# A change to a kernel

A Trainium2 kernel in raw Bass. Each change is traced through the code before it is run; then its result is given, and at the end why.

## The inputs

From the reference program:

~~~python
kernel_name = 'mk_sandwich_d1_jaxref_r4_185ccd'
_drawn_inputs = setup_inputs
def setup_inputs(seed: int=0):
    np.random.seed(seed)
    _w = jnp.asarray
    def _L0_attn_setup():
        import jax, jax.numpy as jnp
        import numpy as np
        EMBED = 1024
        HEADS = 16
        HEAD_DIM = EMBED // HEADS
        ROT = 64
        B, S = (1, 512)
        MASK_VAL = -1000000000.0
        def _rotate_every_two(x):
            r = jnp.stack((x[..., 1::2], x[..., ::2]), axis=-1)
            return r.reshape(x.shape)
        def _fixed_pos_embedding(seq_len, rot_dim):
            inv_freq = 1.0 / 10000.0 ** (jnp.arange(0, rot_dim, 2, dtype=jnp.float32) / rot_dim)
            t = jnp.arange(seq_len, dtype=jnp.float32)
            sinusoid = jnp.einsum('i,j->ij', t, inv_freq)
            return (jnp.sin(sinusoid), jnp.cos(sinusoid))
        def _apply_rotary(x, sin, cos):
            sin = jnp.repeat(sin[None, :, None, :], 2, axis=3)
            cos = jnp.repeat(cos[None, :, None, :], 2, axis=3)
            return x * cos + _rotate_every_two(x) * sin
        key = jax.random.key(seed)
        ks = jax.random.split(key, 5)
        sc = 0.02
        return {'hidden_states': jax.random.normal(ks[0], (B, S, EMBED), jnp.float32), 'Wq': jax.random.normal(ks[1], (EMBED, EMBED), jnp.float32) * sc, 'Wk': jax.random.normal(ks[2], (EMBED, EMBED), jnp.float32) * sc, 'Wv': jax.random.normal(ks[3], (EMBED, EMBED), jnp.float32) * sc, 'Wo': jax.random.normal(ks[4], (EMBED, EMBED), jnp.float32) * sc}
    _L0_attn_in = _L0_attn_setup()
    def _L0_ffn_setup():
        import jax, jax.numpy as jnp
        import numpy as np
        ALPHA = 32
        R = 16
        SCALING = ALPHA / R
        key = jax.random.key(seed)
        k1, k2, k3, k4 = jax.random.split(key, 4)
        B_, S, D = (4, 512, 1024)
        H, r, O = (8, R, 1024)
        x = jax.random.normal(k1, (B_, S, D), dtype=jnp.float32)
        A = jax.random.normal(k2, (H, r, D), dtype=jnp.float32) * 0.02
        Bm = jax.random.normal(k3, (H, O, r), dtype=jnp.float32) * 0.02
        Wr = jax.random.normal(k4, (H, D), dtype=jnp.float32) * 0.02
        br = jnp.zeros((H,), dtype=jnp.float32)
        return {'x': x, 'A': A, 'B': Bm, 'Wr': Wr, 'br': br}
    _L0_ffn_in = _L0_ffn_setup()
    _d = {'L0_attn_hidden_states': _L0_attn_in['hidden_states'], 'L0_attn_Wq': _L0_attn_in['Wq'], 'L0_attn_Wk': _L0_attn_in['Wk'], 'L0_attn_Wv': _L0_attn_in['Wv'], 'L0_attn_Wo': _L0_attn_in['Wo'], 'L0_ffn_A': _L0_ffn_in['A'], 'L0_ffn_B': _L0_ffn_in['B'], 'L0_ffn_Wr': _L0_ffn_in['Wr'], 'L0_ffn_br': _L0_ffn_in['br']}
    _x0 = _d['L0_attn_hidden_states']
    _d['L0_attn_hidden_states'] = jax.random.normal(jax.random.fold_in(jax.random.key(seed), 1), (4, 512, 1024), dtype=_x0.dtype)
    del _x0
    return _d
def setup_inputs(seed=0):
    import zlib
    import numpy as np
    out = dict(_drawn_inputs(seed))
    spreads = {'L0_ffn_br': (0.0, 0.1)}
    factors = {}
    for name, (base, spread) in spreads.items():
        noise = np.random.default_rng([zlib.crc32(name.encode()), seed]).standard_normal(out[name].shape)
        drawn = base * np.exp(spread * noise) if base else spread * noise
        out[name] = jnp.asarray(drawn.astype(out[name].dtype))
    for name, factor in factors.items():
        out[name] = (out[name] * factor).astype(out[name].dtype)
    return out
~~~

## The kernel

This version passes the check below. Parts that the changes do not touch are left out, as marked.

~~~python
from contextlib import ExitStack
import concourse.bass as bass
from concourse import mybir
F32 = mybir.dt.float32
F32R = mybir.dt.float32r
ALU = mybir.AluOpType
ACT = mybir.ActivationFunctionType
AX = mybir.AxisListType
P = 128
EMBED = 1024
SEQ = 512
BATCHES = 4
# ... lines 13 to 15 left out
KC = EMBED // P
PAIRS = HEADS // 2
# ... lines 18 to 20 left out
UNITS = PAIRS * BATCHES
# ... lines 22 to 24 left out
TILES = TOKENS // P
EXPERTS = 8
RANK = 16
HR = EXPERTS * RANK
LOGITS = EXPERTS
WLT = 384
LN_STEPS = 4
ARW = HR + LOGITS
# ... lines 33 to 49 left out
def sandwich_kernel(nc, x, wqkv, wo, ar, bt, br, cos, sin, scratch, out):
    with ExitStack() as ctx:
        def sb(stack, name, shape, dt=F32):
            return stack.enter_context(nc.sbuf_tensor(name, shape, dt))
        def sem(name):
            return ctx.enter_context(nc.semaphore(name))
        bank = [ctx.enter_context(nc.psum_tensor(f"bank{i}", [P, 512], F32)) for i in range(8)]
        grp_ps = bank[0:2]
        sc_ps = bank[2:4]
        pt_ps = bank[4:6]
        o_ps = bank[6]
# ... lines 61 to 67 stand in the diff
        big_lo = sb(ctx, "big_lo", [P, 8192], F32R)
        xT_hi = big_hi[:, :].rearrange("p (b c t) -> p b c t", b=2, c=KC)
        xT_lo = big_lo[:, :].rearrange("p (b c t) -> p b c t", b=2, c=KC)
        w_raw = sb(ctx, "w_raw", [P, 3, EMBED])
# ... lines 72 to 86 left out
        ident = sb(ctx, "ident", [P, P])
        stats = sb(ctx, "stats", [P, 2, 6])
        mv = sb(ctx, "mv", [P, 2])
        hv = sb(ctx, "hv", [P, 1])
        lnv = sb(ctx, "lnv", [P, 1])
        r0 = sb(ctx, "r0", [P, 1])
# ... lines 93 to 98 stand in the diff
        q_hl = sb(sB, "q_hl", [P, 2, 2, SEQ], F32R)
        k_hh = sb(sB, "k_hh", [P, 2, 2, SEQ], F32R)
        k_lo = sb(sB, "k_lo", [P, 2, 2, SEQ], F32R)
        w_sum = sb(sB, "w_sum", [P, EMBED])
# ... lines 103 to 116 left out
        hold_hi = xin[:, 1, :].rearrange("p (c t) -> p c t", c=KC)
        hold_lo = xn[:, 1, :].rearrange("p (c t) -> p c t", c=KC)
# ... lines 119 to 126 stand in the diff
        x1 = sb(sC, "x1", [P, 2, EMBED])
        x1_last = sb(sC, "x1_last", [P, EMBED])
        ar_raw = sb(sC, "ar_raw", [P, KC, ARW])
        br_sb = sb(sC, "br_sb", [P, ARW])
        ar_hl = sb(sC, "ar_hl", [P, KC, 2 * ARW], F32R)
        ar_hi = ar_hl[:, :, 0:ARW]
# ... lines 133 to 138 stand in the diff
        lexp = sb(sC, "lexp", [P, LOGITS])
        lsum = sb(sC, "lsum", [P, 1])
        linv = sb(sC, "linv", [P, 1])
        score = sb(sC, "score", [P, LOGITS])
        wlow = sb(sC, "wlow", [P, HR])
        wlT_hi = sb(sC, "wlT_hi", [P, P], F32R)
        wlT_lo = sb(sC, "wlT_lo", [P, P], F32R)
        res = sb(sC, "res", [P, 2, EMBED])
# ... lines 147 to 152 left out
        ln_stat = sem("ln_stat")
        ln_dve = sem("ln_dve")
        ln_act = sem("ln_act")
        normed = sem("normed")
# ... lines 157 to 160 left out
        v_hi_done = sem("v_hi_done")
        v_lo_done = sem("v_lo_done")
# ... lines 163 to 188 left out
        ffn_in = sem("ffn_in")
# ... lines 190 to 195 left out
        xres_in = [sem(f"xres_in{i}") for i in range(2)]
# ... lines 197 to 203 stand in the diff
        low_done = sem("low_done")
        soft_dve = sem("soft_dve")
        br_zeroed = sem("br_zeroed")
        soft_exp = sem("soft_exp")
        wlow_done = sem("wlow_done")
        wlt_done = sem("wlt_done")
        wlT_hi_done = sem("wlT_hi_done")
# ... lines 211 to 221 stand in the diff
        last_add = sem("last_add")
        out_out = [sem(f"out_out{i}") for i in range(2)]
# ... lines 224 to 226 left out
        def late(count, first):
            return not isinstance(count, int) or count >= first
# ... lines 229 to 246 left out
        def ahead_tile(u):
            return u + EARLY - 2
# ... lines 249 to 273 left out
        def final(t):
            return isinstance(t, int) and t == TILES - 1
# ... lines 276 to 282 stand in the diff
            return not isinstance(t, int) or 0 <= t < TILES
        def ln_first(t):
            return TILES + 3 * t - 1 if late(t, 2) else TILES + 2 * t
        def ln_second(t):
# ... lines 287 to 298 stand in the diff
                if not isinstance(n, int) or n >= EARLY:
                    sp.wait_ge(normed, n)
                elif n >= 4:
                    sp.wait_ge(normed, n - 3)
                dst, loaded, _ = x_buffer(n)
                sp.dma_start(dst, x[bass.ds(n * P, P), :]).then_inc(loaded, 16)
# ... lines 305 to 408 left out
            for h in range(2):
                sp.wait_ge(o_out[h], 16 * UNITS)
            def turn(t, i):
# ... lines 412 to 418 stand in the diff
                    sp.wait_ge(res_done, t - 1)
                    sp.dma_start(out[bass.ds((t - 2) * P, P), :], res[:, i, :]).then_inc(out_out[i], 16)
# ... lines 421 to 424 left out
            with sp.Fori(2, TILES - 4, 2) as t:
                turn(t, 0)
# ... lines 427 to 433 stand in the diff
            pool.memset(ident[:, :], 0.0).then_inc(consts, 1)
            pool.memset(mask[:, :], 0.0).then_inc(consts, 1)
            pool.wait_ge(consts, 2)
            pool.affine_select(out=ident[:, :], in_=ident[:, :], compare_op=ALU.not_equal, fill=1.0,
                               base=0, pattern=[[-1, P]], channel_multiplier=1).then_inc(consts, 1)
            diag = mask[:, SEQ - P:SEQ]
            pool.affine_select(out=diag, in_=diag, compare_op=ALU.is_ge, fill=MASKED,
                               base=0, pattern=[[-1, P]], channel_multiplier=1).then_inc(consts, 1)
# ... lines 442 to 492 left out
            def oT_low(t, i):
                pool.wait_ge(oT_hi_done, t + 1)
                pool.tensor_tensor(oT_lo[:, i, :, :], oT[:, i, :, :], oT_hi[:, i, :, :].bitcast(F32), ALU.subtract
# ... lines 496 to 508 stand in the diff
                turn(t, 0)
# ... lines 510 to 520 stand in the diff
                act.wait_ge(ln_dve, LN_STEPS * n + 1)
# ... lines 522 to 530 stand in the diff
                act.wait_ge(ln_dve, LN_STEPS * (n + 1))
                if isinstance(n, int) and 2 <= n < EARLY:
                    act.wait_ge(tr_done, x_fill((n - 2) // 4, 2 * ((n - 2) % 4) + 1) + 1)
                normal(xn[:, n % 2 if isinstance(n, int) and n < EARLY else 0, :], x_buffer(n)[0]).then_inc(normed, 1)
            def x_chunk(batch, c):
                act.wait_ge(tr_done, x_fill(batch, c) + 1)
                dst = xT_hi[:, batch % 2, 4 * (c % 2):4 * (c % 2) + 4, P * (c // 2):P * (c // 2) + P]
# ... lines 538 to 608 left out
            def slot(pair, b, half, ahead=False):
# ... lines 610 to 615 left out
                for s in range(STEPS):
# ... lines 617 to 652 left out
                    if isinstance(u, int) and u == UNITS + 1:
                        if s == 1:
                            oT_high(2, 0, 32)
# ... lines 656 to 679 stand in the diff
            def oT_high(t, i, count):
                act.wait_ge(oT_in[i], count)
                if late(t, 2):
                    act.wait_ge(y_done, t - 1)
                act.activation(oT_hi[:, i, :, :], oT[:, i, :, :], ACT.Copy).then_inc(oT_hi_done, 1)
# ... lines 685 to 709 left out
            def x2T_high(t, k):
                act.wait_ge(x2t_done, 2 * t + k + 1)
                if late(t, 1) and k == 0:
                    act.wait_ge(low_done, t)
                act.activation(x2T_hi[:, 4 * k:4 * k + 4, :], x2_bank(t, k)[:, :].rearrange("p (c t) -> p c t", c=4),
                               ACT.Copy).then_inc(x2T_hi_done, 1)
# ... lines 716 to 730 stand in the diff
                act.activation(lexp[:, :], low[:, HR:ARW], ACT.Exp, bias=lmax[:, 0:1],
                               accum_out=lsum[:, 0:1]).then_inc(soft_exp, 1)
            def wlT_high(t):
# ... lines 734 to 754 stand in the diff
                turn(t, 0)
                turn(t + 1, 1)
# ... lines 757 to 778 stand in the diff
            mixture(before, 0)
            ln_start(ln_third(last))
            mixture(last, 1)
            act.wait_ge(last_shift, 1)
            act.dma_start(out[last * P:TILES * P, half(1)], res[:, 1, half(1)]).then_inc(out_out[1], 16)
        @block.vector
        def _(dve):
# ... lines 786 to 815 stand in the diff
                ln_stats([tile[:, 0:512], tile[:, 512:1024]])
            def x_half(n, k):
                tile, loaded, count = x_buffer(n)
                dve.wait_ge(loaded, count)
                dve.bn_stats(stats[:, k, :], tile[:, 512 * k:512 * k + 512]).then_inc(ln_stat, 1)
# ... lines 821 to 885 left out
            def o_add(a, h):
# ... lines 887 to 889 left out
                dve.tensor_tensor(o_sum[:, h, :], o_ps[0:DH, :], o_low[:, :], ALU.add).then_inc(osum_done, 1)
            def first_slot():
# ... lines 892 to 901 stand in the diff
# ... lines 902 to 905 left out
            def slot(pair, b, half, ahead=False):
# ... lines 907 to 910 left out
                for s in range(STEPS):
# ... lines 912 to 933 left out
                    if real(u):
                        if s in (4, 5):
                            q_low(u, b, s - 4)
# ... lines 937 to 943 stand in the diff
                        if s == 1:
# ... lines 945 to 964 stand in the diff
                ln_variance(ln_first(t))
# ... lines 966 to 968 left out
            dve.tensor_reduce(sign[:, :], ident[:, 1:P:2], AX.X, ALU.add).then_inc(rope_set, 1)
            dve.wait_ge(rope_set, 1)
            dve.tensor_scalar(sign[:, :], sign[:, :], -2.0, 1.0, ALU.mult, ALU.add).then_inc(rope_set, 1)
            def next_variance(n):
                dve.wait_ge(ln_dve, LN_STEPS * n)
# ... lines 974 to 990 stand in the diff
            x_chunk(0, 4)
            x_half(4, 1)
# ... lines 993 to 1003 stand in the diff
                                     op0=ALU.mult, op1=ALU.add).then_inc(rope_set, 1)
            run_slots(dve, slot)
            def e_stats(t):
# ... lines 1007 to 1021 stand in the diff
                m = 5 * t
                dve.wait_ge(soft_exp, t + 1)
                dve.reciprocal(linv[:, :], lsum[:, :]).then_inc(soft_dve, 1)
                dve.wait_ge(soft_dve, m + 4)
                dve.tensor_scalar(score[:, :], lexp[:, :], linv[:, 0:1], SCORE_SCALE, ALU.mult, ALU.mult
                                  ).then_inc(soft_dve, 1)
                dve.wait_ge(soft_dve, m + 5)
                if late(t, 1):
                    dve.wait_ge(wlt_done, t)
                dve.tensor_tensor(wlow[:, :].rearrange("p (h r) -> p h r", h=EXPERTS),
                                  low[:, 0:HR].rearrange("p (h r) -> p h r", h=EXPERTS),
                                  score[:, :].rearrange("p (h o) -> p h o", o=1).to_broadcast([P, EXPERTS, RANK]),
# ... lines 1034 to 1071 stand in the diff
                turn(t, 0)
                turn(t + 1, 1)
# ... lines 1074 to 1118 stand in the diff
        def _(pe):
            def products(dst, terms, first, last):
                for n, (lhsT, rhs) in enumerate(terms):
# ... lines 1122 to 1226 left out
            def y_half(t, i, k, c0, c1):
                if k == 0 and c0 == 0 and c1 > c0:
                    if isinstance(t, int) and t == 0:
                        pe.wait_ge(rot_done, 2 * UNITS)
                    pe.wait_ge(oT_hi_done, t + 1)
                    pe.wait_ge(oT_lo_done, t + 1)
# ... lines 1233 to 1239 stand in the diff
                    pe.wait_ge(neg_done, STEPS * UNITS)
                for c in range(c0, c1):
                    if isinstance(t, int) and t == 0 and k == 0:
                        pe.wait_ge(wo_hi_done, c + 1)
                        pe.wait_ge(wo_lo_done, c + 1)
                    cols = slice(512 * k, 512 * k + 512)
                    last = products(y_ps[i][k][:, :], [(oT_hi[:, i, c, :], wo_hi[c][:, cols]),
                                                       (oT_lo[:, i, c, :], wo_hi[c][:, cols]),
# ... lines 1248 to 1255 stand in the diff
                for s in range(STEPS):
# ... lines 1257 to 1285 left out
            for n, count in enumerate((6, 7, 4, 0)):
                x_chunk(0, 2 * n)
                x_chunk(0, 2 * n + 1)
# ... lines 1289 to 1315 stand in the diff
                    if c % 4 == 0:
                        pe.wait_ge(x2T_hi_done, 2 * t + c // 4 + 1)
                        pe.wait_ge(x2T_lo_done, 2 * t + c // 4 + 1)
                    pe.matmul(o_ps[:, 0:2 * ARW], x2T_hi[:, c, :], ar_hl[:, c, :], start=c == 0, stop=False)
                    last = pe.matmul(o_ps[:, 0:ARW], x2T_lo[:, c, :], ar_hi[:, c, :], start=False, stop=c == KC - 1)
                last.then_inc(low_done, 1)
            def experts_half(t, k):
                if k == 0:
                    pe.wait_ge(wlT_hi_done, t + 1)
                    pe.wait_ge(wlT_lo_done, t + 1)
# ... lines 1326 to 1334 stand in the diff
                if k == 1:
                    last.then_inc(e_done, 1)
                elif final(t):
                    last.then_inc(last_e, 1)
                elif isinstance(t, int) and t == TILES - 2:
                    last.then_inc(before_e, 1)
            def experts(t):
                experts_half(t, 0)
# ... lines 1343 to 1368 stand in the diff
                turn(t, 0)
                turn(t + 1, 1)
# ... lines 1371 to 1388 stand in the diff
def kernel(L0_attn_hidden_states, L0_attn_Wq, L0_attn_Wk, L0_attn_Wv, L0_attn_Wo, L0_ffn_A, L0_ffn_B, L0_ffn_Wr,
# ... lines 1390 to 1421 left out
~~~

## The check

Each version is built for the chip and then run in the instruction-level simulator with its race detector on. The run must end, and the outputs must be finite and agree with the reference within bounds. A version can fail by a data race, a semaphore race, a deadlock, NaN or inf, wrong values, a read of memory that it has not written, or a refusal by the build. The simulator fills memory that was never written with NaN and refuses most reads of bytes that still belong to an earlier tile.

## Change 1, to the kernel above

~~~diff
--- before.py
+++ after.py
@@ -61,7 +61,7 @@
         tr_ps = bank[7]
         y_ps = [grp_ps, sc_ps]
         sL = ExitStack()
-        spare = sb(sL, "spare", [P, 8192])
+        sb(sL, "below", [P, 8192])
         land = sb(sL, "land", [P, 8192])
         sL.close()
         big_hi = sb(ctx, "big_hi", [P, 8192], F32R)
@@ -93,6 +93,11 @@
         rr = sb(ctx, "rr", [P, 1])
         rstd = sb(ctx, "rstd", [P, 1])
         nmr = sb(ctx, "nmr", [P, 1])
+        rs1 = sb(ctx, "rs1", [P, 1])
+        nm1 = sb(ctx, "nm1", [P, 2])
+        rs2 = sb(ctx, "rs2", [P, 1])
+        nm2 = sb(ctx, "nm2", [P, 1])
+        nm3 = sb(ctx, "nm3", [P, 1])
         rstd_last = sb(ctx, "rstd_last", [P, 1])
         nmr_last = sb(ctx, "nmr_last", [P, 1])
         sB = ExitStack()
@@ -119,8 +124,6 @@
         sB.close()
         sC = ExitStack()
         xres = land[:, EMBED * (KC - 2):EMBED * KC].rearrange("p (i n) -> p i n", i=2)
-        z = spare[:, EMBED * (KC - 2):EMBED * (KC - 1)]
-        xn2 = spare[:, EMBED * (KC - 1):EMBED * KC]
         bt_raw = w_raw[:, 2, :]
         bt_hi = w_hi[:, 2, :]
         bt_lo = w_lo[:, 2, :]
@@ -133,6 +136,10 @@
         ar_lo = ar_hl[:, :, ARW:2 * ARW]
         x2T_hi = sb(sC, "x2T_hi", [P, KC, P], F32R)
         x2T_lo = sb(sC, "x2T_lo", [P, KC, P], F32R)
+        ones = sb(sC, "ones", [P, P])
+        ar_sum = sb(sC, "ar_sum", [P, ARW])
+        col_sum = sb(sC, "col_sum", [P, ARW])
+        base = sb(sC, "base", [P, ARW])
         low_lo = sb(sC, "low_lo", [P, ARW])
         low = sb(sC, "low", [P, ARW])
         lmax = sb(sC, "lmax", [P, 1])
@@ -197,7 +204,13 @@
         oT_hi_done = sem("oT_hi_done")
         oT_lo_done = sem("oT_lo_done")
         y_done = sem("y_done")
+        x1_half = sem("x1_half")
         x1_done = sem("x1_done")
+        ar_sum_done = sem("ar_sum_done")
+        col_done = sem("col_done")
+        col_read = sem("col_read")
+        base_done = sem("base_done")
+        shifted = sem("shifted")
         x2t_done = sem("x2t_done")
         x2T_hi_done = sem("x2T_hi_done")
         x2T_lo_done = sem("x2T_lo_done")
@@ -211,11 +224,11 @@
         wlT_lo_done = sem("wlT_lo_done")
         e_done = sem("e_done")
         res_done = sem("res_done")
-        last_y = sem("last_y")
-        last_z = sem("last_z")
+        y0_done = sem("y0_done")
         last_sum = sem("last_sum")
         last_shift = sem("last_shift")
-        last_xn = sem("last_xn")
+        before_norm = sem("before_norm")
+        before_add = sem("before_add")
         last_e = sem("last_e")
         before_e = sem("before_e")
         last_res = sem("last_res")
@@ -276,7 +289,13 @@
         def half(k):
             return slice(512 * k, 512 * k + 512)
         def x2_bank(t, k):
-            return grp_ps[0] if isinstance(t, int) and t >= TILES - 2 and k == 1 else tr_ps
+            return grp_ps[0] if final(t) and k == 1 else tr_ps
+        def turned_low(t):
+            return (tr_ps if isinstance(t, int) and t == TILES - 2 else o_ps)[:, WLT:WLT + P]
+        def x1_of(t, i):
+            return x1_last if final(t) else x1[:, i, :]
+        def mixed_by(t):
+            return TILES + t + 1
         def e_bank(t, k):
             return sc_ps[k] if final(t) else pt_ps[k]
         def tiled(t):
@@ -287,12 +306,6 @@
             return ln_first(t) + 1
         def ln_third(t):
             return 4 * TILES - 1 if isinstance(t, int) and t == TILES - 1 else TILES + 3 * t + 4
-        def of_last(n):
-            return isinstance(n, int) and n in (ln_first(TILES - 1), ln_second(TILES - 1), ln_third(TILES - 1))
-        def normed_by(n):
-            if isinstance(n, int) and n == ln_third(TILES - 3):
-                return ln_first(TILES - 1) + 1
-            return ln_first(TILES - 1) if isinstance(n, int) and n == ln_first(TILES - 1) else n + 1
         @block.sync
         def _(sp):
             def load_x(n):
@@ -412,7 +425,12 @@
                 more = tiled(t + 2) and not (isinstance(t, int) and t >= TILES - 2)
                 if more and late(t, 2):
                     load_oT(t + 2, i)
-                if final(t - 2):
+                if isinstance(t, int) and t == TILES:
+                    sp.wait_ge(before_add, 1)
+                    sp.dma_start(out[(t - 2) * P:(t - 1) * P, half(0)], res[:, i, half(0)]).then_inc(out_out[i], 16)
+                    sp.wait_ge(res_done, t - 1)
+                    sp.dma_start(out[(t - 2) * P:(t - 1) * P, half(1)], res[:, i, half(1)]).then_inc(out_out[i], 16)
+                elif final(t - 2):
                     sp.wait_ge(last_add, 1)
                     sp.dma_start(out[(TILES - 1) * P:TILES * P, half(0)], res[:, i, half(0)]).then_inc(out_out[i], 16)
                 elif tiled(t - 2):
@@ -427,7 +445,7 @@
                 turn(t + 1, 1)
             for t in range(TILES - 4, TILES + 2):
                 turn(t, t % 2)
-            sp.wait_ge(out_out[0], 16 * TILES // 2)
+            sp.wait_ge(out_out[0], 16 * TILES // 2 + 16)
             sp.wait_ge(out_out[1], 16 * TILES // 2 + 16)
         @block.gpsimd
         def _(pool):
@@ -496,13 +514,12 @@
                                    ).then_inc(oT_lo_done, 1)
             run_slots(pool, slot)
             def mixed(t, i):
-                pool.wait_ge(normed, normed_by(ln_third(t)))
+                pool.wait_ge(normed, mixed_by(t))
                 pool.tensor_tensor(res[:, i, :], res[:, i, :], x1[:, i, :], ALU.add).then_inc(res_done, 1)
             def turn(t, i):
-                if late(t, 3):
-                    mixed(t - 3, 1 - i)
                 if not final(t):
                     oT_low(t + 1, 1 - i)
+                mixed(t - 2, i)
             for t in range(2, 6):
                 turn(t, t % 2)
             with pool.Fori(6, TILES - 2, 2) as t:
@@ -510,11 +527,10 @@
                 turn(t + 1, 1)
             for t in range(TILES - 2, TILES):
                 turn(t, t % 2)
-            pool.wait_ge(last_z, 1)
-            pool.wait_ge(xres_in[1], 16 * TILES // 2)
-            pool.tensor_tensor(x1_last[:, half(0)], z[:, half(0)], xres[:, 1, half(0)], ALU.add).then_inc(x1_done, 1)
-            mixed(TILES - 3, 1)
-            mixed(TILES - 2, 0)
+            pool.wait_ge(before_norm, 1)
+            pool.tensor_tensor(res[:, 0, half(0)], res[:, 0, half(0)], x1[:, 0, half(0)], ALU.add).then_inc(before_add, 1)
+            pool.wait_ge(normed, mixed_by(TILES - 2))
+            pool.tensor_tensor(res[:, 0, half(1)], res[:, 0, half(1)], x1[:, 0, half(1)], ALU.add).then_inc(res_done, 1)
         @block.scalar
         def _(act):
             def ln_start(n):
@@ -522,9 +538,6 @@
                 act.activation(lnv[:, :], hv[:, :], ACT.Ln, scale=-2.0).then_inc(ln_act, 1)
                 act.wait_ge(ln_act, 2 * n + 1)
                 act.activation(r0[:, :], lnv[:, :], ACT.Exp, scale=-0.5).then_inc(ln_act, 1)
-            def ln_rstd(n):
-                ln_start(n)
-                act.wait_ge(ln_dve, LN_STEPS * n + LN_STEPS)
             def normal(dst, src, of_tile=(nmr, rstd)):
                 return act.activation(dst, src, ACT.Identity, bias=of_tile[0][:, 0:1], scale=of_tile[1][:, 0:1])
             def x_normal(n):
@@ -656,24 +669,15 @@
                         if s == 2:
                             ln_start(ln_first(0))
                         if s == 3:
-                            y_normal(0, 0)
                             act.wait_ge(ffn_in, 32)
                             act.activation(ar_hi, ar_raw[:, :, :], ACT.Copy).then_inc(ffn_hi_done, 1)
                             o_lower(u - 2, 1)
                         if s == 4:
                             ln_start(ln_second(0))
-                            x1_normal(0, 0)
                     if isinstance(u, int) and u == UNITS and s == 5:
                         act.wait_ge(bt_in, 16)
                         act.wait_ge(grp_done, 3 * UNITS)
                         act.activation(bt_hi, bt_raw, ACT.Copy).then_inc(bt_hi_done, 1)
-            def y_normal(t, i):
-                act.wait_ge(ln_dve, LN_STEPS * (ln_first(t) + 1))
-                normal(z[:, half(0)], y_ps[i][0][:, :])
-                normal(z[:, half(1)], y_ps[i][1][:, :]).then_inc(normed, 1)
-            def x1_normal(t, i):
-                act.wait_ge(ln_dve, LN_STEPS * (ln_second(t) + 1))
-                normal(xn2, x1[:, i, :]).then_inc(normed, 1)
             def wo_high(c):
                 act.wait_ge(wo_in[c], 16)
                 act.activation(wo_hi[c], wo_raw[c], ACT.Copy).then_inc(wo_hi_done, 1)
@@ -716,15 +720,17 @@
             def shift(dst):
                 return act.activation(dst, dst, ACT.Identity, bias=nmr_last[:, 0:1], scale=1.0)
             def mixture(t, i):
-                act.wait_ge(ln_dve, LN_STEPS * (ln_third(t) + 1))
+                act.wait_ge(shifted, t + 1)
                 if late(t, 2):
                     act.wait_ge(out_out[i], 8 * (t - i))
                 if final(t):
                     normal(res[:, i, half(0)], e_bank(t, 0)[:, :], (nmr_last, rstd_last)).then_inc(last_res, 1)
-                    act.wait_ge(last_sum, 2)
+                    act.wait_ge(last_sum, 1)
                     shift(res[:, i, half(1)]).then_inc(last_shift, 1)
                 else:
-                    normal(res[:, i, half(0)], e_bank(t, 0)[:, :])
+                    first = normal(res[:, i, half(0)], e_bank(t, 0)[:, :])
+                    if isinstance(t, int) and t == TILES - 2:
+                        first.then_inc(before_norm, 1)
                     normal(res[:, i, half(1)], e_bank(t, 1)[:, :]).then_inc(normed, 1)
             def logits_exp(t):
                 act.wait_ge(soft_dve, 5 * t + 3)
@@ -734,21 +740,20 @@
                 act.wait_ge(wlt_done, t + 1)
                 if late(t, 1):
                     act.wait_ge(e_done, t)
-                act.activation(wlT_hi[:, :], o_ps[:, WLT:WLT + P], ACT.Copy).then_inc(wlT_hi_done, 1)
+                act.activation(wlT_hi[:, :], turned_low(t), ACT.Copy).then_inc(wlT_hi_done, 1)
             def turn(t, i):
-                x2T_high(t - 2, 0)
-                if late(t, 3):
-                    mixture(t - 3, 1 - i)
-                x2T_high(t - 2, 1)
                 ln_start(ln_first(t - 1))
                 if not final(t):
                     oT_high(t + 1, 1 - i, 8 * (t + i) + 16)
-                y_normal(t - 1, 1 - i)
                 logits_exp(t - 2)
+                ln_start(ln_second(t - 1))
                 wlT_high(t - 2)
-                ln_start(ln_second(t - 1))
-                x1_normal(t - 1, 1 - i)
+                x2T_high(t - 1, 0)
                 ln_start(ln_third(t - 2))
+                x2T_high(t - 1, 1)
+                mixture(t - 2, i)
+            x2T_high(0, 0)
+            x2T_high(0, 1)
             for t in range(2, 6):
                 turn(t, t % 2)
             with act.Fori(6, TILES - 2, 2) as t:
@@ -757,22 +762,12 @@
             for t in range(TILES - 2, TILES):
                 turn(t, t % 2)
             last, before = TILES - 1, TILES - 2
-            x2T_high(before, 0)
             ln_start(ln_first(last))
-            x2T_high(before, 1)
-            act.wait_ge(ln_dve, LN_STEPS * (ln_first(last) + 1))
-            normal(z[:, half(0)], y_ps[1][0][:, :], (nmr_last, rstd_last)).then_inc(last_z, 1)
-            act.wait_ge(last_sum, 1)
-            shift(x1_last[:, half(1)]).then_inc(normed, 1)
-            mixture(TILES - 3, 1)
+            x2T_high(last, 0)
+            logits_exp(before)
+            x2T_high(last, 1)
             ln_start(ln_second(last))
-            logits_exp(before)
-            act.wait_ge(ln_dve, LN_STEPS * (ln_second(last) + 1))
-            normal(xn2[:, half(0)], x1_last[:, half(0)], (nmr_last, rstd_last)).then_inc(last_xn, 1)
-            normal(xn2[:, half(1)], x1_last[:, half(1)], (nmr_last, rstd_last)).then_inc(normed, 1)
             wlT_high(before)
-            x2T_high(last, 0)
-            x2T_high(last, 1)
             logits_exp(last)
             wlT_high(last)
             ln_start(ln_third(before))
@@ -786,30 +781,24 @@
             def ln_stats(src):
                 dve.bn_stats(stats[:, 0, :], src[0]).then_inc(ln_stat, 1)
                 dve.bn_stats(stats[:, 1, :], src[1]).then_inc(ln_stat, 1)
-            def layernorm(n, src):
-                ln_stats(src)
-                ln_variance(n)
-                ln_scale(n)
             def ln_variance(n):
                 dve.wait_ge(ln_stat, 3 * n + 2)
                 dve.sem_inc(gate_dve, 1)
                 dve.bn_aggr(mv[:, :], stats[:, :, :].rearrange("p a b -> p (a b)")).then_inc(ln_stat, 1)
                 dve.wait_ge(ln_stat, 3 * n + 3)
                 dve.tensor_scalar(hv[:, :], mv[:, 1:2], EPS, -0.5, ALU.add, ALU.mult).then_inc(ln_dve, 1)
-            def ln_scale(n):
+            def ln_scale(n, over=rstd, shift=nmr, read_by=None):
                 dve.wait_ge(ln_act, 2 * n + 2)
                 dve.wait_ge(ln_dve, LN_STEPS * n + 1)
                 dve.tensor_scalar(rr[:, :], r0[:, :], hv[:, 0:1], r0[:, 0:1], ALU.mult, ALU.mult).then_inc(ln_dve, 1)
-                over, shift = (rstd_last, nmr_last) if of_last(n) else (rstd, nmr)
-                if of_last(n):
-                    if n > ln_first(TILES - 1):
-                        dve.wait_ge(normed, normed_by(ln_first(TILES - 1) if n == ln_second(TILES - 1) else ln_second(TILES - 1)))
-                elif late(n, 1):
-                    dve.wait_ge(normed, normed_by(ln_third(TILES - 3)) if isinstance(n, int) and n == ln_third(TILES - 2) else n)
+                if read_by is not None:
+                    dve.wait_ge(normed, read_by)
                 dve.wait_ge(ln_dve, LN_STEPS * n + 2)
                 dve.tensor_scalar(over[:, :], rr[:, :], 1.5, r0[:, 0:1], ALU.add, ALU.mult).then_inc(ln_dve, 1)
                 dve.wait_ge(ln_dve, LN_STEPS * n + 3)
-                dve.tensor_scalar(shift[:, :], mv[:, 0:1], over[:, 0:1], -1.0, ALU.mult, ALU.mult).then_inc(ln_dve, 1)
+                dve.tensor_scalar(shift[:, 0:1], mv[:, 0:1], over[:, 0:1], -1.0, ALU.mult, ALU.mult).then_inc(ln_dve, 1)
+            def x_scale(n):
+                ln_scale(n, rstd, nmr, n if late(n, 1) else None)
             def x_stats(n):
                 tile, loaded, count = x_buffer(n)
                 dve.wait_ge(loaded, count)
@@ -892,10 +881,10 @@
                 x_half(6, 1)
                 ln_variance(6)
                 rotate(0, 0, 0)
-                ln_scale(6)
+                x_scale(6)
                 x_variance(7)
                 x_chunk(1, 0)
-                ln_scale(7)
+                x_scale(7)
                 x_chunk(1, 1)
                 q_low(0, 0, 0)
                 q_low(0, 0, 1)
@@ -937,7 +926,7 @@
                         if s == 7 and not leads:
                             k_low(u, b, 0)
                     if prepares(u, ahead) and s == 6:
-                        ln_scale(ahead_tile(u) + 1)
+                        x_scale(ahead_tile(u) + 1)
                     if ahead and s in HOLD_AT:
                         hold_chunk(u, HOLD_AT.index(s), half, ahead)
                     if isinstance(u, int) and u == UNITS + 1:
@@ -945,20 +934,40 @@
                             y_variance(0, 0)
                         if s == 3:
                             dve.memset(br_sb[:, 0:HR], 0.0).then_inc(br_zeroed, 1)
-                            ln_scale(ln_first(0))
-                            x1_sum(0, 0)
-                            dve.wait_ge(x1_done, 1)
-                            layernorm(ln_second(0), [x1[:, 0, 0:512], x1[:, 0, 512:1024]])
+                            dve.memset(ones[:, :], 1.0).then_inc(ar_sum_done, 1)
+                            y_scale(0, 0)
+                            x1_halves(0, 0)
+                            x1_stats(0, 0, 0)
+                            x1_stats(0, 0, 1)
+                            ln_variance(ln_second(0))
                             o_add(u - 2, 1)
+                            x1_scale(0)
                             dve.wait_ge(ffn_hi_done, 1)
                             dve.tensor_tensor(ar_lo, ar_raw[:, :, :], ar_hi.bitcast(F32), ALU.subtract
                                               ).then_inc(ffn_lo_done, 1)
-            def x1_sum(t, i):
-                dve.wait_ge(normed, normed_by(ln_first(t)))
+                            dve.tensor_reduce(ar_sum[:, :], ar_raw[:, :, :].rearrange("p c n -> p n c"), AX.X, ALU.add
+                                              ).then_inc(ar_sum_done, 1)
+            def half_stats(k, src):
+                dve.bn_stats(stats[:, k, :], src).then_inc(ln_stat, 1)
+            def y_scale(t, i):
+                ln_scale(ln_first(t), rs1, nm1[:, i:i + 1])
+            def x1_halves(t, i):
+                dve.wait_ge(ln_dve, LN_STEPS * (ln_first(t) + 1))
                 dve.wait_ge(xres_in[i], 8 * (t - i) + 16)
-                if late(t, 2):
+                if late(t, 2) and not final(t):
                     dve.wait_ge(res_done, t - 1)
-                dve.tensor_tensor(x1[:, i, :], z, xres[:, i, :], ALU.add).then_inc(x1_done, 1)
+                for k, read in enumerate((x1_half, x1_done)):
+                    dve.scalar_tensor_tensor(out=x1_of(t, i)[:, half(k)], in0=y_ps[i][k][:, :], scalar=rs1[:, 0:1],
+                                             in1=xres[:, i, half(k)], op0=ALU.mult, op1=ALU.add).then_inc(read, 1)
+            def x1_stats(t, i, k):
+                dve.wait_ge((x1_half, x1_done)[k], t + 1)
+                half_stats(k, x1_of(t, i)[:, half(k)])
+            def x1_scale(t):
+                ln_scale(ln_second(t), rs2, nm2)
+            def low_base(t):
+                dve.wait_ge(ln_dve, LN_STEPS * (ln_second(t) + 1))
+                dve.scalar_tensor_tensor(out=base[:, :], in0=col_sum[:, :], scalar=nm2[:, 0:1], in1=br_sb[:, :],
+                                         op0=ALU.mult, op1=ALU.add).then_inc(base_done, 1)
             def y_variance(t, i):
                 dve.wait_ge(y_done, t + 1)
                 ln_stats([y[:, :] for y in y_ps[i]])
@@ -974,17 +983,17 @@
                 ln_variance(n)
             x_variance(0)
             x_stats(1)
-            ln_scale(0)
+            x_scale(0)
             next_variance(1)
-            ln_scale(1)
+            x_scale(1)
             x_stats(2)
             next_variance(2)
             x_stats(3)
-            ln_scale(2)
+            x_scale(2)
             next_variance(3)
             x_chunk(0, 0)
             x_chunk(0, 1)
-            ln_scale(3)
+            x_scale(3)
             x_chunk(0, 2)
             x_chunk(0, 3)
             x_half(4, 0)
@@ -993,11 +1002,11 @@
             next_variance(4)
             for c in range(5, CHUNKS):
                 x_chunk(0, c)
-            ln_scale(4)
+            x_scale(4)
             x_stats(5)
             next_variance(5)
             x_half(6, 0)
-            ln_scale(5)
+            x_scale(5)
             dve.wait_ge(tables_in, 32)
             dve.wait_ge(rope_set, 2)
             dve.scalar_tensor_tensor(out=rope[:, :], in0=raw[:, :], scalar=sign[:, 0:1], in1=rope[:, :],
@@ -1007,15 +1016,20 @@
                 dve.wait_ge(e_done, t + 1)
                 ln_stats([e_bank(t, k)[:, :] for k in range(2)])
                 ln_variance(ln_third(t))
+            def e_scale(t, i):
+                over, bias = (rstd_last, nmr_last) if final(t) else (rstd, nmr)
+                ln_scale(ln_third(t), over, nm3, None if final(t) else mixed_by(t - 1))
+                dve.wait_ge(ln_dve, LN_STEPS * (ln_third(t) + 1))
+                dve.tensor_tensor(bias[:, :], nm3[:, :], nm1[:, i:i + 1], ALU.add).then_inc(shifted, 1)
             def low_sum(t):
                 m = 5 * t
                 dve.wait_ge(low_done, t + 1)
-                if isinstance(t, int) and t == 0:
-                    dve.wait_ge(br_zeroed, 1)
-                    dve.wait_ge(ffn_in, 32)
-                dve.tensor_tensor(low_lo[:, :], o_ps[:, ARW:2 * ARW], br_sb[:, :], ALU.add).then_inc(soft_dve, 1)
+                dve.wait_ge(base_done, t + 1)
+                dve.scalar_tensor_tensor(out=low_lo[:, :], in0=o_ps[:, ARW:2 * ARW], scalar=rs2[:, 0:1], in1=base[:, :],
+                                         op0=ALU.mult, op1=ALU.add).then_inc(soft_dve, 1)
                 dve.wait_ge(soft_dve, m + 1)
-                dve.tensor_tensor(low[:, :], o_ps[:, 0:ARW], low_lo[:, :], ALU.add).then_inc(soft_dve, 1)
+                dve.scalar_tensor_tensor(out=low[:, :], in0=o_ps[:, 0:ARW], scalar=rs2[:, 0:1], in1=low_lo[:, :],
+                                         op0=ALU.mult, op1=ALU.add).then_inc(soft_dve, 1)
                 dve.wait_ge(soft_dve, m + 2)
                 dve.tensor_reduce(lmax[:, :], low[:, HR:ARW], AX.X, ALU.max, negate=True).then_inc(soft_dve, 1)
             def weigh(t):
@@ -1034,38 +1048,42 @@
                                   ALU.mult).then_inc(wlow_done, 1)
             def wlT_low(t):
                 dve.wait_ge(wlT_hi_done, t + 1)
-                dve.tensor_tensor(wlT_lo[:, :], o_ps[:, WLT:WLT + P], wlT_hi[:, :].bitcast(F32), ALU.subtract
+                dve.tensor_tensor(wlT_lo[:, :], turned_low(t), wlT_hi[:, :].bitcast(F32), ALU.subtract
                                   ).then_inc(wlT_lo_done, 1)
-            def scaled_sum(dst, bank_k, src, n, over):
-                dve.wait_ge(ln_dve, LN_STEPS * (n + 1))
-                dve.scalar_tensor_tensor(out=dst, in0=bank_k[:, :], scalar=over[:, 0:1], in1=src,
-                                         op0=ALU.mult, op1=ALU.add).then_inc(last_sum, 1)
             def x2T_low(t, k):
                 dve.wait_ge(x2T_hi_done, 2 * t + k + 1)
                 dve.tensor_tensor(x2T_lo[:, 4 * k:4 * k + 4, :], x2_bank(t, k)[:, :].rearrange("p (c t) -> p c t", c=4),
                                   x2T_hi[:, 4 * k:4 * k + 4, :].bitcast(F32), ALU.subtract).then_inc(x2T_lo_done, 1)
-            def half_stats(k, src):
-                dve.bn_stats(stats[:, k, :], src).then_inc(ln_stat, 1)
             def turn(t, i):
                 dve.wait_ge(y_done, t)
-                half_stats(0, y_ps[1 - i][0][:, :])
-                if late(t, 3):
-                    ln_scale(ln_third(t - 3))
-                x2T_low(t - 2, 0)
                 half_stats(1, y_ps[1 - i][1][:, :])
                 ln_variance(ln_first(t - 1))
-                x2T_low(t - 2, 1)
-                ln_scale(ln_first(t - 1))
+                y_scale(t - 1, 1 - i)
+                x1_halves(t - 1, 1 - i)
                 low_sum(t - 2)
-                x1_sum(t - 1, 1 - i)
+                x1_stats(t - 1, 1 - i, 0)
                 weigh(t - 2)
-                dve.wait_ge(x1_done, t)
-                half_stats(0, x1[:, 1 - i, half(0)])
-                half_stats(1, x1[:, 1 - i, half(1)])
+                x1_stats(t - 1, 1 - i, 1)
+                ln_variance(ln_second(t - 1))
+                x1_scale(t - 1)
+                low_base(t - 1)
                 wlT_low(t - 2)
-                ln_variance(ln_second(t - 1))
-                ln_scale(ln_second(t - 1))
                 e_stats(t - 2)
+                x2T_low(t - 1, 0)
+                e_scale(t - 2, i)
+                x2T_low(t - 1, 1)
+                dve.wait_ge(y0_done, t)
+                half_stats(0, y_ps[i][0][:, :])
+            dve.wait_ge(col_done, 1)
+            dve.tensor_copy(col_sum[:, :], tr_ps[:, 0:ARW]).then_inc(col_read, 1)
+            dve.wait_ge(ffn_in, 32)
+            dve.wait_ge(br_zeroed, 1)
+            dve.wait_ge(col_read, 1)
+            low_base(0)
+            x2T_low(0, 0)
+            x2T_low(0, 1)
+            dve.wait_ge(y0_done, 1)
+            half_stats(0, y_ps[1][0][:, :])
             for t in range(2, 6):
                 turn(t, t % 2)
             with dve.Fori(6, TILES - 2, 2) as t:
@@ -1074,45 +1092,39 @@
             for t in range(TILES - 2, TILES):
                 turn(t, t % 2)
             last, before = TILES - 1, TILES - 2
-            dve.wait_ge(last_y, 1)
-            half_stats(0, y_ps[1][0][:, :])
-            ln_scale(ln_third(TILES - 3))
             dve.wait_ge(y_done, TILES)
             half_stats(1, y_ps[1][1][:, :])
             ln_variance(ln_first(last))
-            x2T_low(before, 0)
-            ln_scale(ln_first(last))
-            dve.wait_ge(xres_in[1], 16 * TILES // 2)
-            scaled_sum(x1_last[:, half(1)], y_ps[1][1], xres[:, 1, half(1)], ln_first(last), rstd_last)
-            x2T_low(before, 1)
-            dve.wait_ge(normed, normed_by(ln_first(last)))
-            half_stats(1, x1_last[:, half(1)])
-            dve.wait_ge(x1_done, TILES)
-            half_stats(0, x1_last[:, half(0)])
+            y_scale(last, 1)
+            x1_halves(last, 1)
+            low_sum(before)
+            x1_stats(last, 1, 0)
+            x2T_low(last, 0)
+            x1_stats(last, 1, 1)
             ln_variance(ln_second(last))
-            low_sum(before)
-            ln_scale(ln_second(last))
+            x2T_low(last, 1)
+            x1_scale(last)
+            low_base(last)
             weigh(before)
+            low_sum(last)
             wlT_low(before)
-            x2T_low(last, 0)
-            x2T_low(last, 1)
+            weigh(last)
             dve.wait_ge(before_e, 1)
             half_stats(0, e_bank(before, 0)[:, :])
-            low_sum(last)
+            wlT_low(last)
             dve.wait_ge(e_done, before + 1)
             half_stats(1, e_bank(before, 1)[:, :])
-            weigh(last)
             ln_variance(ln_third(before))
-            wlT_low(last)
-            ln_scale(ln_third(before))
+            e_scale(before, 0)
             dve.wait_ge(last_e, 1)
             half_stats(0, e_bank(last, 0)[:, :])
             dve.wait_ge(e_done, TILES)
             half_stats(1, e_bank(last, 1)[:, :])
             ln_variance(ln_third(last))
-            ln_scale(ln_third(last))
+            e_scale(last, 1)
             dve.wait_ge(out_out[1], 8 * (last - 1))
-            scaled_sum(res[:, 1, half(1)], e_bank(last, 1), x1_last[:, half(1)], ln_third(last), rstd_last)
+            dve.scalar_tensor_tensor(out=res[:, 1, half(1)], in0=e_bank(last, 1)[:, :], scalar=rstd_last[:, 0:1],
+                                     in1=x1_last[:, half(1)], op0=ALU.mult, op1=ALU.add).then_inc(last_sum, 1)
             dve.wait_ge(last_res, 1)
             dve.tensor_tensor(res[:, 1, half(0)], res[:, 1, half(0)], x1_last[:, half(0)], ALU.add).then_inc(last_add, 1)
         @block.tensor
@@ -1233,7 +1245,7 @@
                     if isinstance(t, int) and t == 1:
                         pe.wait_ge(neg_done, STEPS * UNITS - 1)
                     if late(t, 2):
-                        pe.wait_ge(normed, normed_by(ln_first(t - 2)))
+                        pe.wait_ge(x1_done, t - 1)
                 if isinstance(t, int) and t == 0 and k == 1 and c0 == 0:
                     pe.wait_ge(v_read, UNITS)
                 if isinstance(t, int) and t == 1 and k == 1 and c0 == 0:
@@ -1248,8 +1260,8 @@
                                                        (oT_hi[:, i, c, :], wo_lo[c][:, cols])], c == 0, c == KC - 1)
                 if k == 1 and c1 == KC:
                     last.then_inc(y_done, 1)
-                elif final(t) and c1 == KC:
-                    last.then_inc(last_y, 1)
+                elif k == 0 and c1 == KC and late(t, 1):
+                    last.then_inc(y0_done, 1)
             def slot(pair, b, half, ahead=False):
                 u = 2 * pair + b + UPH * half
                 n = pair + PAIRS * half
@@ -1289,27 +1301,30 @@
                 warm(count)
             project(0, 0, 0, 0, 0, GROUP_MM, True)
             run_slots(pe, slot)
-            def x2_turn(t, k):
-                if k == 0 and final(t):
-                    pe.wait_ge(last_xn, 1)
-                elif k == 0 or final(t):
-                    pe.wait_ge(normed, normed_by(ln_second(t)))
-                if isinstance(t, int) and t >= TILES - 2:
-                    turned = 2 * t - 1 if t == TILES - 1 and k == 0 else 2 * t
-                    pe.wait_ge(x2T_hi_done, turned)
-                    pe.wait_ge(x2T_lo_done, turned)
-                elif late(2 * t + k, 1):
+            def x2_turn(t, i, k):
+                pe.wait_ge((x1_half, x1_done)[k], t + 1)
+                if isinstance(t, int) and t == 0 and k == 0:
+                    pe.wait_ge(col_read, 1)
+                elif not (final(t) and k == 1):
                     pe.wait_ge(x2T_hi_done, 2 * t + k)
                     pe.wait_ge(x2T_lo_done, 2 * t + k)
+                src = x1_of(t, i)
                 for c in range(4):
-                    last = pe.transpose(x2_bank(t, k)[:, P * c:P * c + P], xn2[:, P * (4 * k + c):P * (4 * k + c) + P],
+                    last = pe.transpose(x2_bank(t, k)[:, P * c:P * c + P], src[:, P * (4 * k + c):P * (4 * k + c) + P],
                                         ident[:, :])
                 last.then_inc(x2t_done, 1)
+            def columns():
+                pe.wait_ge(ar_sum_done, 2)
+                pe.wait_ge(v_hi_done, UNITS)
+                pe.wait_ge(v_lo_done, UNITS)
+                pe.matmul(tr_ps[:, 0:ARW], ones[:, :], ar_sum[:, :], start=True, stop=True).then_inc(col_done, 1)
             def low_rank(t):
                 if isinstance(t, int) and t == 0:
                     pe.wait_ge(ffn_lo_done, 1)
                     pe.wait_ge(osum_done, HEADS * BATCHES)
-                if late(t, 1):
+                if final(t):
+                    pe.wait_ge(soft_dve, 5 * t - 3)
+                elif late(t, 1):
                     pe.wait_ge(wlT_hi_done, t)
                     pe.wait_ge(wlT_lo_done, t)
                 for c in range(KC):
@@ -1326,9 +1341,9 @@
                     if isinstance(t, int) and t == 0:
                         pe.wait_ge(bt_lo_done, 1)
                     if final(t):
-                        pe.wait_ge(normed, normed_by(ln_first(t)))
+                        pe.wait_ge(x1_done, TILES)
                     elif late(t, 1):
-                        pe.wait_ge(normed, normed_by(ln_third(t - 1)))
+                        pe.wait_ge(normed, mixed_by(t - 1))
                 cols = slice(512 * k, 512 * k + 512)
                 last = products(e_bank(t, k)[:, :], [(wlT_hi[:, :], bt_hi[:, cols]), (wlT_lo[:, :], bt_hi[:, cols]),
                                                      (wlT_hi[:, :], bt_lo[:, cols])], True, True)
@@ -1343,26 +1358,30 @@
                 experts_half(t, 1)
             def low_turn(t):
                 pe.wait_ge(wlow_done, t + 1)
-                pe.transpose(o_ps[:, WLT:WLT + P], wlow[:, :], ident[:, :]).then_inc(wlt_done, 1)
+                pe.transpose(turned_low(t), wlow[:, :], ident[:, :]).then_inc(wlt_done, 1)
             def keep_warm(count):
                 for _ in range(count):
                     pe.matmul(grp_ps[1][:, :], wo_hi[0][:, 0:P], wo_hi[0][:, 0:512], start=True, stop=True)
             def turn(t, i):
-                first = 1 if isinstance(t, int) and t == 2 else 0
-                turned, mixed = (2, 4) if final(t) else (3, 5)
-                y_half(t, i, 0, 0, first)
-                x2_turn(t - 2, 0)
-                y_half(t, i, 0, first, 3)
-                x2_turn(t - 2, 1)
-                y_half(t, i, 0, 3, 6)
+                y_half(t, i, 0, 0, 1)
                 low_rank(t - 2)
-                y_half(t, i, 0, 6, KC)
-                y_half(t, i, 1, 0, turned)
+                y_half(t, i, 0, 1, 7)
                 low_turn(t - 2)
-                y_half(t, i, 1, turned, mixed)
+                y_half(t, i, 0, 7, KC)
+                y_half(t, i, 1, 0, 1)
                 experts(t - 2)
-                y_half(t, i, 1, mixed, KC)
-            y_half(1, 1, 1, 0, KC)
+                y_half(t, i, 1, 1, 2)
+                x2_turn(t - 1, 1 - i, 0)
+                y_half(t, i, 1, 2, 3)
+                x2_turn(t - 1, 1 - i, 1)
+                y_half(t, i, 1, 3, KC)
+            y_half(1, 1, 1, 0, 3)
+            columns()
+            y_half(1, 1, 1, 3, 5)
+            x2_turn(0, 0, 0)
+            y_half(1, 1, 1, 5, 6)
+            x2_turn(0, 0, 1)
+            y_half(1, 1, 1, 6, KC)
             for t in range(2, 6):
                 turn(t, t % 2)
             with pe.Fori(6, TILES - 2, 2) as t:
@@ -1371,18 +1390,15 @@
             for t in range(TILES - 2, TILES):
                 turn(t, t % 2)
             last, before = TILES - 1, TILES - 2
-            x2_turn(before, 0)
-            x2_turn(before, 1)
-            keep_warm(7)
             low_rank(before)
-            keep_warm(12)
+            keep_warm(6)
+            x2_turn(last, 1, 0)
+            x2_turn(last, 1, 1)
+            keep_warm(5)
+            low_rank(last)
             low_turn(before)
-            x2_turn(last, 0)
-            x2_turn(last, 1)
-            experts_half(before, 0)
-            low_rank(last)
-            experts_half(before, 1)
-            keep_warm(6)
+            keep_warm(3)
+            experts(before)
             low_turn(last)
             keep_warm(3)
             experts(last)
~~~

### Trace

1. The hunks, in order.
   - `spare` becomes unnamed `below`, so `land` keeps its address; `z` and `xn2` go.
   - New statistics `rs1`, `nm1` [P,2], `rs2`, `nm2`, `nm3`; new sC tensors `ones`, `ar_sum`, `col_sum`, `base`.
   - Semaphores: `x1_half`, `ar_sum_done`, `col_done`, `col_read`, `base_done`, `shifted`, `y0_done`, `before_norm`, `before_add` arrive; `last_y`, `last_z`, `last_xn` go.
   - Helpers: `x2_bank`, `turned_low`, `x1_of`, `mixed_by`.
   - Sync: tile 14 is stored in halves. Pool: `mixed(t - 2, i)`. ACT: no `y_normal`/`x1_normal`, reordered turn.
   - DVE: `x1_halves`, `low_base`, `e_scale`, reordered turn. PE: transposes x1 itself, adds `columns()`, reorders turn and tail.

2. Does the arithmetic still give the layer? x1 is now `rs1*y + xres`, lacking nm1, a per-row constant, so the second layernorm is unchanged by it. `low = rs2*(x1·ar) + nm2*col_sum + br`, with col_sum formed as ones-transposed times `ar_sum`, is the normalised product. The output bias is `nm3 + nm1`, which restores the constant. Tile 15: half 0 is `normal(..., (nmr_last, rstd_last))` plus `x1_last`; half 1 is `rstd_last*e + x1_last`, then `shift`. Both agree.

3. Layernorm numbering with TILES = 16: first(0)=16, second(0)=17, first(1)=18, second(1)=19, third(0)=20, first(2)=21. Turn 2 performs 18, 19, 20; turn 3 performs 21, 22, 23; the tail performs 60, 61, 62, 63. `ln_scale` has four ln_dve increments, LN_STEPS. Each n has two stats and one aggregate, so `3 * n + 2` holds. The early `half_stats(0, y_ps[i][0])` closes a turn after `ln_variance(ln_third(t - 2))`, so `stats` is free. ACT's `ln_start` calls follow the same sequence.

4. Who may still read an overwritten statistic? `rs1`, `rs2`, `nm2`, `nm3`, `nm1` have only DVE readers, and each read precedes the next write in DVE's code, with a DVE wait on a later `ln_dve` increment between the two: `low_sum(t - 2)` reads rs2 and base before `x1_scale(t - 1)` and `low_base(t - 1)`. nm1's column alternates by tile: turn t writes 1-i and `e_scale(t - 2, i)` reads i. Fresh values are guarded by ln_dve or base_done waits, as the Trainium skill's page on the Vector engine requires for a same-engine read after write. `rstd`/`nmr` are read by ACT; `e_scale` waits `normed >= 16+t`, which covers mixture(t-1), and for t=0 all sixteen x tiles.

5. x1 storage. Tile t overwrites tile t-2's slot after `res_done >= t-1`. Pool's mixed(t-2) is increment t-1, and it follows mixture(t-2), e_done and hence the transposes of x1(t-2). Tile 15 uses `x1_last`. Tile 14: `before_norm`, Pool half 0, `before_add`, store; half 1 makes res_done 15, which sync awaits at t=16. out_out[0] then totals eight stores plus one, the final `16 * TILES // 2 + 16`.

6. PSUM y banks. `y_half(t)` waits `x1_done >= t-1`, after tile t-2's statistics and both halves were read. `y0_done` reaches t after tile t's half 0 because tile 0 is excluded; DVE then reads `y_ps[i][0]` while PE writes the other bank. Tile 1's call for k=0 lies in left-out slot lines; nothing printed contradicts one call ending at KC.

7. tr_ps. `columns()` waits v_hi_done and v_lo_done for UNITS, DVE copies, `col_read` releases x2_turn(0,0). Later x2_turns wait `x2T_hi_done` and `x2T_lo_done >= 2t+k`. Tile 15's k=1 uses grp_ps[0], whose tile 14 values were read before x1_done 15, awaited in turn 15. Could `low_turn(14)` into tr_ps hit readers of x2(15)? `low_rank(15)` first waits 31 and 32 on both counters, so it cannot.

8. o_ps. `low_rank(15)` waits soft_dve 72 = 14*5+2, the second `low_sum(14)` step, so the logits were read; wlT of tile 13 was read by wlT_low(13), earlier on DVE. `low_turn(15)` follows wlow_done 16. `wlT_high(15)` waits e_done 15, protecting wlT.

9. Expert banks: pt_ps for t=14 waits normed 30, mixture(13). sc_ps for t=15 waits x1_done 16. `keep_warm` writes grp_ps[1], free since x1_done 15.

10. Is there a cycle in a turn? PE low_rank(t-2) needs x2T from the previous turn; DVE low_sum, ACT logits_exp, DVE weigh, PE low_turn, ACT wlT_high, DVE wlT_low, PE experts, DVE e_stats, PE x2_turn, ACT x2T_high, DVE x2T_low, ACT ln_start(third), e_scale, mixture. ACT's second `ln_start` needs DVE's variance after weigh, which needs logits_exp, ahead of it. y0_done is posted before PE's experts. In the tail ACT's logits_exp(15) needs soft_dve 78, from low_sum(15), which needs low_done 16; low_rank(15) needs nothing of wlT. No cycle shows.

11. In the slot at UNITS+1, DVE waits ln_act from ACT s=2, then o_add needs o_lower at ACT s=3, then x1_scale needs ACT s=4. The orders agree.

12. New bytes. `ones`, `ar_sum`, `col_sum`, `base` are written before their reads (`ar_sum_done >= 2`, `col_read`, `base_done`). They overlay sB space: ones begins at 8192+4096+4352+544+8704+4096+4096 = 34080 bytes, past w_sum's end at 28672, in a tensor from lines left out. The memset comes after `y_done >= 1`, so PE work before tile 0's y is ordered; whether that tensor serves the last unit cannot be read. The new tensors take about 2.2 KiB in all.

13. Operands: each scalar_tensor_tensor has one PSUM tensor and one SBUF tensor, legal by the Trainium skill's PSUM page; Pool touches no PSUM.

14. Every printed counter and bank handoff closes. The riskiest new access is the early memset of `ones` over sB space, guarded by `dve.wait_ge(y_done, t + 1)` as far as printed lines go. The forecast is a pass, with a data race there as the leftover risk.

Verdict before the run: it passes the check (chance of passing: 77 in 100).

### Result

The version passed the check.

## Why change 1 passed

A near version failed with a data race:

~~~text
PsumBankConflict: PSUM bank conflict (core 0): PE WRITE(bank6) and the earlier DVE READ(bank6) both use PSUM bank 6, partitions 0-31, and nothing orders them: the earlier instruction is DVE instruction #2051 and engine PE is only synchronized with DVE instructions through #2050.
[cut]
~~~

From that version to this one:

~~~diff
--- before.py
+++ after.py
@@ -291,4 +291,6 @@
         def x2_bank(t, k):
             return grp_ps[0] if final(t) and k == 1 else tr_ps
+        def turned_low(t):
+            return (tr_ps if isinstance(t, int) and t == TILES - 2 else o_ps)[:, WLT:WLT + P]
         def x1_of(t, i):
             return x1_last if final(t) else x1[:, i, :]
@@ -739,5 +741,5 @@
                 if late(t, 1):
                     act.wait_ge(e_done, t)
-                act.activation(wlT_hi[:, :], o_ps[:, WLT:WLT + P], ACT.Copy).then_inc(wlT_hi_done, 1)
+                act.activation(wlT_hi[:, :], turned_low(t), ACT.Copy).then_inc(wlT_hi_done, 1)
             def turn(t, i):
                 ln_start(ln_first(t - 1))
@@ -1047,5 +1049,5 @@
             def wlT_low(t):
                 dve.wait_ge(wlT_hi_done, t + 1)
-                dve.tensor_tensor(wlT_lo[:, :], o_ps[:, WLT:WLT + P], wlT_hi[:, :].bitcast(F32), ALU.subtract
+                dve.tensor_tensor(wlT_lo[:, :], turned_low(t), wlT_hi[:, :].bitcast(F32), ALU.subtract
                                   ).then_inc(wlT_lo_done, 1)
             def x2T_low(t, k):
@@ -1357,5 +1359,5 @@
             def low_turn(t):
                 pe.wait_ge(wlow_done, t + 1)
-                pe.transpose(o_ps[:, WLT:WLT + P], wlow[:, :], ident[:, :]).then_inc(wlt_done, 1)
+                pe.transpose(turned_low(t), wlow[:, :], ident[:, :]).then_inc(wlt_done, 1)
             def keep_warm(count):
                 for _ in range(count):
~~~

The tightest place is the tail. PE runs `low_rank(last)` and then `low_turn(before)`, while DVE runs `weigh(before)` and then `low_sum(last)`. `low_turn(before)` waits only for `wlow_done` 15, which the last instruction of `weigh(before)` posts. The next DVE instructions are the two reads of `o_ps` in `low_sum(last)`, and nothing makes PE wait for them.

The near version wrote tile 14's transpose into `o_ps[:, WLT:WLT + P]`, in bank 6. The message fits: PE is synchronized with DVE through #2050, likely that last `weigh(before)` instruction, and the read is #2051, likely the first `low_sum(last)` instruction. The message names no source line. Columns 384 to 511 do not overlap columns 0 to 271, but the deciding rule, in the message and in the skill page on PSUM, goes by bank and quadrant, not by address.

Here `turned_low` puts tile 14 in `tr_ps`, bank 7. Its readers of tile 15's first half are done, because `low_rank(last)` waited for 31 and 32 on `x2T_hi_done` and `x2T_lo_done`. The transpose of tile 15 returns to `o_ps` safely, since `wlow_done` 16 comes after both `low_sum(last)` reads. In loop turns no later `low_sum` runs ahead of `low_turn`. The chip was not run.

The trace in hindsight. Step 7 decided it in part: it asked whether `low_turn(14)` in `tr_ps` could hit readers of tile 15 and closed that with the 31 and 32 waits. Step 8 closed `low_turn(15)`. Neither said why tile 14 must leave `o_ps`: the unawaited reads in `low_sum(15)`.

Step 13 is false: "each scalar_tensor_tensor has one PSUM tensor and one SBUF tensor". `low_base` takes `col_sum` and `br_sb`, both SBUF; both start at partition 0, so it stays legal. Step 3 is also false in one clause: `ln_scale` has three `ln_dve` increments, and the fourth of LN_STEPS is posted by `ln_variance` on `hv`; the counts still close.

Steps 6, 11 and 12 rested partly on left-out lines. The pass settles, for the simulator, the doubt over the `ones` memset that step 14 carried.

To carry over. When a tail is reordered so that one tile's PSUM result is consumed after the next tile's product, check that the wait before each PE write covers every read of that bank by another engine, including reads of other columns.
